# A change to a kernel

A Trainium2 kernel in raw Bass. Each change is traced through the code before it is run; then its result is given, and at the end why.

## The inputs

From the reference program:

~~~python
kernel_name = 'mk_gnn_preln_d4_gnn_r32_fa12d4'
~~~

The reference program's inputs, by name, type and shape:

~~~text
x: float32 [3125, 128]
src: int32 [100000]
dst: int32 [100000]
edge_attr_64: float32 [100000, 64]
edge_type_4: int32 [100000]
edge_weight: float32 [100000]
edge_weight1: float32 [100000, 1]
node_vec1: float32 [3125, 1]
L1_gnn_W: float32 [128, 128]
L1_gnn_att_src: float32 [8, 16]
L1_gnn_att_dst: float32 [8, 16]
L1_gnn_bias: float32 [128]
L2_gnn_W1: float32 [4, 128, 128]
L2_gnn_b1: float32 [128]
L2_gnn_W2: float32 [4, 128, 128]
L2_gnn_b2: float32 [128]
L2_gnn_W3: float32 [4, 128, 128]
L2_gnn_b3: float32 [128]
L3_gnn_Wq: float32 [128, 128]
L3_gnn_bq: float32 [128]
L3_gnn_Wk: float32 [128, 128]
L3_gnn_bk: float32 [128]
L3_gnn_Wv: float32 [128, 128]
L3_gnn_bv: float32 [128]
L3_gnn_We: float32 [64, 8]
L3_gnn_be: float32 [8]
L3_gnn_Wc1: float32 [1, 32]
L3_gnn_bc1: float32 [32]
L3_gnn_Wc2: float32 [32, 8]
L3_gnn_bc2: float32 [8]
L3_gnn_Wd1: float32 [1, 16]
L3_gnn_bd1: float32 [16]
L3_gnn_Wd2: float32 [16, 8]
L3_gnn_bd2: float32 [8]
L3_gnn_Wo: float32 [128, 128]
L3_gnn_bo: float32 [128]
L3_gnn_gamma: float32 [128]
L3_gnn_beta: float32 [128]
~~~

## The kernel

This version passes the check below. Parts that the changes do not touch are left out, as marked.

~~~python
import concourse.bass as bass
from concourse import mybir
from contextlib import ExitStack
F32 = mybir.dt.float32
I32 = mybir.dt.int32
BF16 = mybir.dt.bfloat16
ALU = mybir.AluOpType
ACT = mybir.ActivationFunctionType
AXX = mybir.AxisListType.X
P = 128
N = 3125
D = 128
W = -(-N // P)
NP = W * P
E = 100000
SB = 8
EC = -(-E // (P * 16)) * 16
TE = -(-E // P)
TILE_COLS = -(-TE // P) * P
PAD_DST = 16383
SEND = 7
SENDS = EC // SEND
HEADS = 8
C = D // HEADS
CH = 16
TILES_MIN = -(-E // P) + W
G = 4
R = 4
PSUM_BANK = 512
TG = -(-TILES_MIN // CH)
while (TG * CH) % (R * G) or TG % 3:
    TG += 1
T = TG * CH
SLOTS = T * P
# ... lines 35 to 41 stand in the diff
TT = HT + T
BLOCK = TYPES * P
SHARES = 2 * KD
SPENT = 30
BIG = 1e38
EPS = 1e-5
THETA = (0.5, 0.3, 0.2, 0.1)
class Chain:
    def __init__(self, engine, sem):
        self.engine, self.sem, self.n = engine, sem, 0
    def __call__(self, instruction):
        instruction.then_inc(self.sem, 1)
        self.n += 1
        self.engine.wait_ge(self.sem, self.n)
class Core:
    def __init__(self, nc):
        self.nc, self.held, self.spent = nc, [], []
    def sb(self, ctx, name, shape, dt=F32):
        return ctx.enter_context(self.nc.sbuf_tensor(name, shape, dt))
    def sem(self, name):
        handle = self.nc.alloc_semaphore(name=name)
        self.held[-1].append(handle)
        return handle
    def pool_dma_sems(self, name, places=R):
        return [self.nc.alloc_semaphore(name=f"{name}{h}") for h in range(places)]
def own_semaphores(stage):
    def run(k, *args, **kwargs):
        k.held.append([])
        stage(k, *args, **kwargs)
        k.spent += k.held.pop()
        if len(k.spent) >= SPENT:
            with k.nc.Block() as block:
                @block.gpsimd
                def _(pool):
                    for handle in k.spent:
                        pool.sem_clear(handle)
            for handle in k.spent:
                k.nc.release_semaphore(handle)
            k.spent = []
    return run
def in_one_block(k, *stages):
    with k.nc.Block() as block:
        engines = {"sync": block.sync, "gpsimd": block.gpsimd, "vector": block.vector,
                   "scalar": block.scalar, "tensor": block.tensor}
        for name in engines:
            bodies = [stage[name] for stage in stages if name in stage]
            if bodies:
                @engines[name]
                def _(engine):
                    for body in bodies:
                        body(engine)
def bc(ap, shape):
    return ap.to_broadcast(shape)
def windows_of(packed):
    return [packed // W ** g % W for g in range(G - 1)] + [packed // W ** (G - 1)]
def rows_in(ap):
    return ap.rearrange("(w p) c -> p w c", p=P)
@own_semaphores
def setup(k, io):
    nc = k.nc
    s_load, s_io, s_v = k.sem("x_loaded"), k.sem("iotas_made"), k.sem("setup_steps")
    s_id, s_ones = k.sem("identity_made"), k.sem("ones_made")
    with nc.Block() as block:
        @block.sync
        def _(sp):
            full = N // P
            sp.wait_ge(s_v, 1)
            sp.dma_start(k.x[:, 0:full, :], rows_in(io["x"][0:full * P, :])).then_inc(s_load, 16)
            sp.dma_start(k.x[0:N - full * P, full, :], io["x"][full * P:N, :]).then_inc(s_load, 16)
            sp.wait_ge(s_load, 32)
        @block.gpsimd
        def _(pool):
            pool.iota(k.iota[:, :], [[1, P]], base=0, channel_multiplier=0,
                      allow_small_or_imprecise_dtypes=True).then_inc(s_io, 1)
            pool.iota(k.pid[:, :], [[1, 1]], base=0, channel_multiplier=1,
                      allow_small_or_imprecise_dtypes=True).then_inc(s_io, 1)
        @block.vector
        def _(v):
            v.memset(k.x[:, :, :], 0.0).then_inc(s_v, 1)
            v.memset(k.ones[:, :], 1.0).then_inc(s_ones, 1)
# ... lines 122 to 254 left out
def pair_places(k, ctx, key, node_dst, tmp, heavy, light_key, room, room_free):
# ... lines 256 to 264 left out
    def ranks(v, step, hit, rank, posf):
# ... lines 266 to 297 left out
        levels = [(b + 1, CAPS[b] - (CAPS[b + 1] if b + 1 < KD else 0)) for b in range(KD)]
# ... lines 299 to 650 left out
def sort_and_count(k, io, edges, tiles, unsorted):
# ... lines 652 to 654 left out
    with ExitStack() as ctx:
# ... lines 656 to 674 left out
        first_i = k.sb(ctx, "first_tile", [1, W - KD + 1], I32)
        behind_i = k.sb(ctx, "behind_tile", [1, W - KD], I32)
# ... lines 677 to 709 left out
        def overflow(v, step):
            far, key_near, count = rec[:, :, 3], typ[:, :], pick[:, 0:W]
            step(v.tensor_scalar(key_near, far, KD * P - 0.5, 1000.0, ALU.is_gt, ALU.mult))
# ... lines 713 to 729 left out
        def one_hots(v, n, t, b):
# ... lines 731 to 735 left out
            v.tensor_scalar(hot_dst[:, bass.ds(place, 1), :].rearrange("p a c -> p (a c)"),
                            iota[:, bass.ds(b * P + KD * P, P)], shifted[:, 1, bass.ds(t, 1)], None, ALU.is_equal)\
                .then_inc(s_hot, 1)
        def vector(v):
# ... lines 740 to 764 left out
            step(v.tensor_copy(near_i[:, :], k.first_dst[0:1, KD:KD + 1]))
            step(v.tensor_scalar(first_i[:, :], k.first_dst[0:1, KD:W + 1], k.first_dst[0:1, KD:KD + 1], None,
                                 ALU.subtract))
            step(v.tensor_scalar(behind_i[:, :], first_i[:, 1:W - KD + 1], 1.0, None, ALU.add))
# ... lines 769 to 776 left out
            with v.Fori(0, W - KD) as b:
# ... lines 778 to 787 left out
        def scalar(act):
# ... lines 789 to 794 left out
            with act.Fori(0, W - KD) as b:
# ... lines 796 to 799 left out
                act.copy(k.deg[:, bass.ds(b + KD, 1)], k.ps[B - 1][:, banks[-1][2]:banks[-1][2] + 1]).then_inc(s_row, 1)
# ... lines 801 to 808 left out
        def tensor(pe):
# ... lines 810 to 837 left out
            with pe.Fori(0, W - KD) as b:
# ... lines 839 to 860 left out
        def sync(sp):
            attr["sync"](sp)
            sp.sem_inc(s_out, 16)
            with sp.Fori(0, W - KD) as b:
                sp.wait_ge(s_crow, (b + 2) * B)
                sp.nop(nofuse=True)
                sp.dma_start(k.counts[:, :, bass.ds(b * P + KD * P, P)].rearrange("w p d -> p w d"), crow[:, :, :])\
                    .then_inc(s_out, 16)
            sp.wait_ge(s_out, 16 * (W - KD) + 16)
# ... lines 870 to 1185 left out
                        pe.wait_ge(s_kept, w - K + 1)
                    pe.matmul(k.ps[2 + w % K][:, 0:cols], src_t[:, g % 2, u, :], weights, start=True, stop=True)\
                        .then_inc(s_mm, 1)
        def sync(sp):
            for windows in groups:
                sp.wait_ge(s_kept, windows[-1] + 1)
                to, what = store(windows[0], windows[-1] + 1)
                sp.dma_start(to, what).then_inc(s_out, 16)
            sp.wait_ge(s_out, 16 * len(groups))
        stage = {"scalar": scalar, "vector": vector, "tensor": tensor}
        if store is not None:
            stage["sync"] = sync
        in_one_block(k, stage)
@own_semaphores
def vector_steps(k, tag, steps, loads=(), stores=()):
    nc = k.nc
    s_ld, s_v, s_st = k.sem(f"{tag}_loads"), k.sem(f"{tag}_v"), k.sem(f"{tag}_stores")
    done = {}
    with nc.Block() as block:
        @block.vector
        def _(v):
            step = Chain(v, s_v)
            if loads:
                v.wait_ge(s_ld, 16 * len(loads))
            if steps is not None:
                steps(v, step)
            done["n"] = step.n
        @block.sync
        def _(sp):
            for dst, src in loads:
                sp.dma_start(dst, src).then_inc(s_ld, 16)
            if stores and steps is not None:
                sp.wait_ge(s_v, done["n"])
            for dst, src in stores:
                sp.dma_start(dst, src).then_inc(s_st, 16)
            if stores:
                sp.wait_ge(s_st, 16 * len(stores))
@own_semaphores
def split(k, tag, src, parts):
    with ExitStack() as ctx:
        rest = k.sb(ctx, f"{tag}_rest", [P, W, src.shape[2]])
        def steps(v, step):
            step(v.tensor_copy(parts[:, :, 0, :], src[:, :, :]))
            step(v.tensor_tensor(rest[:, :, :], src[:, :, :], parts[:, :, 0, :], ALU.subtract))
            step(v.tensor_copy(parts[:, :, 1, :], rest[:, :, :]))
            step(v.tensor_tensor(rest[:, :, :], rest[:, :, :], parts[:, :, 1, :], ALU.subtract))
            step(v.tensor_copy(parts[:, :, 2, :], rest[:, :, :]))
        vector_steps(k, f"{tag}_split", steps)
def loc_rows(k, ctx):
    C7 = -(-T // P)
    turned = k.sb(ctx, "loc_turned", [P, C7, P], BF16)
    beyond = k.sb(ctx, "loc_beyond", [R * G, P], BF16)
    s_tr, s_kept, s_set, s_st = (k.sem(f"loc_{name}") for name in ("turned", "kept", "beyond_set", "stored"))
    per = PSUM_BANK // P
    halves = [range(c, min(c + per, C7)) for c in range(0, C7, per)]
    wide = lambda c: min(P, T - c * P)
    def tensor(pe):
        for n, blocks in enumerate(halves):
            if n > 0:
                pe.wait_ge(s_kept, len(halves[n - 1]) * n)
            for c in blocks:
                ins = pe.transpose(k.ps[7][0:wide(c), (c - blocks[0]) * P:(c - blocks[0] + 1) * P],
                                   k.loc[:, c * P:c * P + wide(c)], k.ident[:, :])
            ins.then_inc(s_tr, 1)
    def scalar(act):
        for n, blocks in enumerate(halves):
            act.wait_ge(s_tr, n + 1)
            for c in blocks:
                act.copy(turned[0:wide(c), c, :], k.ps[7][0:wide(c), (c - blocks[0]) * P:(c - blocks[0] + 1) * P])\
                    .then_inc(s_kept, 1)
    def vector(v):
        v.memset(beyond[:, :], -1.0).then_inc(s_set, 1)
    def sync(sp):
        sp.wait_ge(s_kept, C7)
        whole = T // P
        sp.dma_start(k.loc_rows[0:whole * P, :].rearrange("(c q) e -> q c e", q=P), turned[:, 0:whole, :])\
            .then_inc(s_st, 16)
        sp.dma_start(k.loc_rows[whole * P:T, :], turned[0:T - whole * P, whole, :]).then_inc(s_st, 16)
        sp.wait_ge(s_set, 1)
        sp.dma_start(k.loc_rows[T:T + R * G, :], beyond[:, :]).then_inc(s_st, 16)
        sp.wait_ge(s_st, 48)
    return {"tensor": tensor, "scalar": scalar, "vector": vector, "sync": sync}
class PairBlocks:
    STEPS, PARTS, RING, PLACES = 2, 2 * R, 5, 4
    def __init__(self, k, ctx, edge, wide):
        self.k, self.edge, self.wide = k, edge, wide
        self.first = [sum(CAPS[:b]) for b in range(KD + 1)]
        self.near = k.sb(ctx, "pair_staged", [P, 2, S, RS])
        self.hot_w = k.sb(ctx, "pair_hot_weight", [P, self.PLACES, BLOCK])
        self.hot_d = k.sb(ctx, "pair_hot_dst", [P, self.PLACES, P])
        self.block_of = k.sb(ctx, "pair_block", [P, 2, KD, BLOCK])
        self.s_near, self.s_hot, self.s_used, self.s_kept = (
            k.sem(f"pair_{name}") for name in ("staged", "hot", "summed", "kept"))
        self.s_st = [k.sem(f"pair_stored{q}") for q in range(2)]
    def part(self, p):
        return range(p * S // self.PARTS, (p + 1) * S // self.PARTS)
    def window(self, j):
        return next(b for b in range(KD) if j < self.first[b + 1])
    def bank(self, b):
        return self.k.ps[2 + b % self.RING][:, 0:BLOCK]
    def one_hots(self, v, a, q, p):
        if p == 0:
            v.wait_ge(self.s_near, a + 1)
        for j in self.part(p):
            place = (q * S + j) % self.PLACES
            v.wait_ge(self.s_used, a * S + (j + 1))
            v.nop(nofuse=True)
            v.tensor_scalar(self.hot_w[:, place, :], self.wide[:, :], self.near[:, q, j, 1:2],
                            self.near[:, q, j, 2:3], ALU.is_equal, ALU.mult).then_inc(self.s_hot, 1)
            v.tensor_scalar(self.hot_d[:, place, :], self.k.iota[:, :], self.near[:, q, j, 3:4], None,
                            ALU.is_equal).then_inc(self.s_hot, 1)
    def sums(self, pe, a, q, p):
        for j in self.part(p):
            b, place = self.window(j), (q * S + j) % self.PLACES
            if j == self.first[b]:
                pe.wait_ge(self.s_kept, a * KD + (b + 1))
            pe.wait_ge(self.s_hot, a * (2 * S) + (2 * j + 2))
            pe.nop(nofuse=True)
            pe.matmul(self.bank(b), self.hot_d[:, place, :], self.hot_w[:, place, :], start=j == self.first[b],
                      stop=j + 1 == self.first[b + 1]).then_inc(self.s_used, 1)
    def stage(self, act, a, q):
        self.near_copy(act, self.edge[:, bass.ds(a * S, S), :], q)
    def near_copy(self, act, what, q):
        act.copy(self.near[:, q, :, :], what).then_inc(self.s_near, 1)
    def keep(self, act, a, q, p, i):
        if p == 0:
            act.wait_ge(self.s_st[q], i * 16 + 16)
        for j in self.part(p):
            b = self.window(j)
            if j + 1 == self.first[b + 1]:
                act.wait_ge(self.s_used, a * S + (self.PLACES + j + 1))
                act.nop(nofuse=True)
                act.copy(self.block_of[:, q, b, :], self.bank(b)).then_inc(self.s_kept, 1)
    def store(self, sp, a, q):
        sp.wait_ge(self.s_kept, a * KD + (self.RING + KD))
        sp.nop(nofuse=True)
        sp.dma_start(self.k.pairs[:, :, bass.ds(a, 1), :].rearrange("b p a c -> p b (a c)"),
                     self.block_of[:, q, :, :]).then_inc(self.s_st[q], 16)
def pair_keys(v, step, k, edge, wide, ctx):
    typ = k.sb(ctx, "pair_type", [P, W * S])
    for t in range(TYPES):
        step(v.tensor_scalar(wide[:, t * P:(t + 1) * P], k.iota[:, :], float(t * P), None, ALU.add))
    step(v.scalar_tensor_tensor(typ[:, :], edge[:, :, 3], -float(TYPES), edge[:, :, 0], ALU.mult, ALU.add))
    step(v.scalar_tensor_tensor(edge[:, :, 1], typ[:, :], float(P), edge[:, :, 1], ALU.mult, ALU.add))
    by_src = edge[:, :, :].rearrange("p (a s) r -> p a s r", s=S)
    step(v.scalar_tensor_tensor(by_src[:, :, :, 1], bc(k.iota[:, 0:W].unsqueeze(2), [P, W, S]), -float(P),
                                by_src[:, :, :, 1], ALU.mult, ALU.add))
    at = 0
    for b in range(KD):
        if b > 0:
            step(v.tensor_scalar(by_src[:, :, at:at + CAPS[b], 3], by_src[:, :, at:at + CAPS[b], 3], -float(b * P),
                                 None, ALU.add))
        at += CAPS[b]
@own_semaphores
def edge_rows(k, tag, table_src, cols_src, by_dst, cols_dst, consume, keep_rows=None, pick=None, beside=None):
    steps = T // (R * G)
    AHEAD = R - 1
    with ExitStack() as ctx:
        a = k.sb(ctx, f"{tag}_by_src", [P, R, G, cols_src])
        st = k.sb(ctx, f"{tag}_st", [P, R, G], I32)
        loc = k.sb(ctx, f"{tag}_loc", [P, R, G * P], BF16)
        hot_t = k.sb(ctx, f"{tag}_hot_t", [P, R, G, P], BF16)
        pairs = beside(ctx) if beside is not None else None
        s_hot, s_mm, s_done = (k.sem(f"{tag}_{name}") for name in ("hot", "by_dst_made", "consumed"))
        s_st, s_loc, s_kept = ([k.sem(f"{tag}_{name}{r}") for r in range(R)] for name in ("staged", "loc_loaded", "kept"))
        s_row = k.pool_dma_sems(f"{tag}_gathered")
        if G * cols_dst <= PSUM_BANK:
# ... lines 1353 to 1355 left out
        def over_groups(engine, body):
# ... lines 1357 to 1361 left out
            per, half = PairBlocks.STEPS, W // 2
# ... lines 1363 to 1368 left out
            for i in range(half * 2 * per, steps):
                for r in range(R):
                    p = (i - half * 2 * per) * R + r
                    body(i * R + r, r, i, (W - 1, 0, p, half, False) if p < PairBlocks.PARTS else None)
# ... lines 1373 to 1424 left out
        def tensor(pe):
            pe.sem_inc(s_mm, 1)
            if pairs is not None:
                pe.sem_inc(pairs.s_used, pairs.PLACES)
                pe.sem_inc(pairs.s_kept, pairs.RING)
# ... lines 1430 to 1444 left out
        def sync(sp):
# ... lines 1446 to 1464 left out
            else:
                for s in pairs.s_st:
                    sp.sem_inc(s, 16)
                per = PairBlocks.STEPS
# ... lines 1469 to 1653 left out
def count_product(k, tag, rows, acc, before=(), after=()):
# ... lines 1655 to 1700 left out
def near_counts(k):
    COLS, OVER = KD * P, 4
    first = [sum(CAPS[:b]) for b in range(KD + 1)]
    window = [b for b in range(KD) for _ in range(CAPS[b])]
    banks = [(c, c * PSUM_BANK, min(PSUM_BANK, COLS - c * PSUM_BANK)) for c in range(-(-COLS // PSUM_BANK))]
    B = len(banks)
    with ExitStack() as ctx:
# ... lines 1708 to 1742 left out
        def vector(v):
# ... lines 1744 to 1752 left out
            for b in range(KD):
# ... lines 1754 to 1778 left out
            v.tensor_copy(k.deg[:, 0:KD], k.ps[6][:, 0:KD]).then_inc(s_deg, 1)
# ... lines 1780 to 1789 left out
        def tensor(pe):
# ... lines 1791 to 1818 left out
            for b in range(KD):
# ... lines 1820 to 1982 left out
def layer_relational(k, io):
# ... lines 1984 to 1987 left out
    RING = 6
    groups = [range(w, min(w + U, W)) for w in range(0, W, U)]
    STEPS = KD * len(groups)
    SUPERS = T // (R * G)
    slots = list(range(len(groups) - 1, STEPS - len(groups)))
    after = [slots[n * len(slots) // SHARES] for n in range(SHARES)]
    table = nc.dram_tensor("l2_table", [NP, TYPES * D], F32).ap()
    with ExitStack() as ctx:
# ... lines 1996 to 2058 left out
        ring = k.sb(ctx, "l2_blocks", [P, RING, U * BLOCK])
# ... lines 2060 to 2067 left out
        s_ld = [k.sem(f"l2_block_loaded{q}") for q in range(RING)]
# ... lines 2069 to 2072 left out
        def sync(sp):
            def load(m):
                b, c = divmod(m % STEPS, len(groups))
                a0, a1 = groups[c][0], groups[c][-1] + 1
                if m >= RING:
                    sp.wait_ge(s_dense, m - RING + 1)
                sp.dma_start(ring[:, m % RING, 0:(a1 - a0) * BLOCK],
                             k.pairs[b, :, a0:a1, :].rearrange("p a c -> p (a c)")).then_inc(s_ld[m % RING], 16)
            for m in range(RING):
                load(m)
            for r in range(ROUNDS):
# ... lines 2084 to 2087 left out
                for m in range(r * STEPS + RING, min((r + 1) * STEPS + RING, ROUNDS * STEPS)):
# ... lines 2089 to 2115 left out
        def vector(v):
            step = Chain(v, s_up)
            for r in range(ROUNDS):
# ... lines 2119 to 2126 left out
                for c, windows in enumerate(groups):
# ... lines 2128 to 2130 left out
                    v.wait_ge(s_dense, (r + 1) * STEPS - len(groups) + c + 1)
# ... lines 2132 to 2142 left out
        def tensor(pe):
# ... lines 2144 to 2146 left out
            for r in range(ROUNDS):
# ... lines 2148 to 2156 left out
                def dense(i):
                    m = r * STEPS + i
                    b, c = divmod(i, len(groups))
                    n = len(groups[c])
                    pe.wait_ge(s_ld[m % RING], 16 * (m // RING + 1))
                    blocks = ring[:, m % RING, :].rearrange("p (a t s) -> p a t s", t=TYPES, s=P)
                    for t in range(TYPES):
                        ins = pe.matmul(k.ps[c][:, 0:n * P].rearrange("p (a s) -> p a s", s=P),
                                        rows[:, b, t * D:(t + 1) * D], blocks[:, 0:n, t, :],
                                        start=b == 0 and t == 0, stop=b == KD - 1 and t == TYPES - 1)
# ... lines 2167 to 2181 left out
                for i in range(STEPS):
# ... lines 2183 to 2315 left out
def program(nc, io, out):
    with ExitStack() as ctx:
        k = Core(nc)
        k.psum = ctx.enter_context(nc.psum_tensor("psum", [P, 8 * PSUM_BANK], F32))
# ... lines 2320 to 2327 left out
        k.before = k.sb(ctx, "before", [P, P])
# ... lines 2329 to 2347 left out
        k.pairs = nc.dram_tensor("pair_blocks", [KD, P, W, BLOCK], F32).ap()
# ... lines 2349 to 2389 left out
~~~

## The check

Each version is built for the chip and then run in the instruction-level simulator with its race detector on. The run must end, and the outputs must be finite and agree with the reference within bounds. A version can fail by a data race, a semaphore race, a deadlock, NaN or inf, wrong values, a read of memory that it has not written, or a refusal by the build. The simulator fills memory that was never written with NaN and refuses most reads of bytes that still belong to an earlier tile.

## Change 1, to the kernel above

~~~diff
--- before.py
+++ after.py
@@ -35,7 +35,7 @@
 L = TG * P
 RS = 4
 TYPES = 4
-CAPS = (7, 3, 2, 2, 2, 2, 1, 1, 1, 1)
+CAPS = (7, 3, 2, 2, 2, 2, 1, 1, 1, 1, 1, 1)
 KD = len(CAPS)
 S = sum(CAPS)
 HT = -(-W * S // CH) * CH
~~~

### Trace

1. The diff has one hunk. `CAPS` gains two ones. `KD` goes 10→12, `S` 22→24, `HT` from ceil(550/16)·16 = 560 to 608, and `SHARES` 20→24. The DRAM `pairs` array, `block_of`, `near`, the sort loops over `W - KD`, the near-count banks, the layer-2 `STEPS` and the pair PSUM ring all follow.

2. Does the far range still fit? W = ceil(3125/128) = 25, so `Fori(0, W - KD)` makes 13 trips instead of 15. The last slice is `b * P + KD * P` = 12·128 + 1536 = 3072, ending at 3200 = NP. `first_i` has W−KD+1 = 14 columns and reads `first_dst[0:1, KD:W + 1]`, also 14 wide. The sync wait becomes 16·13+16, matching 13 stores and one `sem_inc`. This closes.

3. Do the near-count banks overflow? `COLS` = 12·128 = 1536, giving banks of 512, 512 and 512 columns where the last was 256. B stays 3. `k.deg[:, 0:KD]` reads 12 columns of `ps[6]`. The printed part holds; its matmul lines are left out.

4. Layer 2: `ring` is indexed by the global m in both `load` and `dense`, `m % RING` with threshold `16 * (m // RING + 1)`. RING = 6 therefore need not divide `STEPS`. The PSUM bank is `k.ps[c]`, independent of KD. `U` is in omitted lines, but the formula closes for any group count.

5. Edge schedule: TILES_MIN = 782+25 = 807, TG = 51, T = 816, steps = 51. half = 12, so 48 steps serve 24 windows and the last 3 steps carry p = 0..11, of which 8 are used. `part(p)` now gives 3 slots each, 0..2 through 21..23. All are covered.

6. One-hot ring: `place = (q * S + j) % 4`. With S = 24 a second window starts at place 0, and 24 is a multiple of 4, so reuse is every 4 products. `s_used >= a*24 + j + 1`, starting from 4 credits, means product n−4 is complete. For a=1, j=0 the wait is 25, so 21 products (0..20) are done, and place 0 was last read by product 20. This closes exactly.

7. PSUM ring: `bank(b)` is `ps[2 + b % 5]`, and the PE waits `s_kept >= a * KD + (b + 1)` with 5 initial credits. Is bank reuse always five windows apart?
   - a=0, b=0..4: waits 1..5, met by the credits.
   - a=0, b=5: wait 6, so copy 0 is done; bank ps[2] was last read by copy 0. Correct.
   - a=0, b=10: wait 11, so copies 0..5 are done; ps[2] was last read by copy 5. Correct.
   - a=0, b=11: ps[3], wait 12, copies 0..6. Correct.
   - a=1, b=0: wait 13, so 8 copies (0..7) are done. The bank is ps[2], last used by b=10 of a=0, whose copy is number 10.
   With KD = 10 the previous occupant was number 5 and the wait of 11 covered it. With 12 it no longer does.

8. Does another wait order copy 10 before that matmul? `s_hot >= 50` leads to DVE, which waited `s_used >= 25` (products 0..20) and `s_near >= 2`. Product 22 feeds b=10, and `s_used` says nothing about ScalarE. `s_near` comes from ScalarE's `stage` for a=1. It would order the copy only if staging followed the final `keep`. Those call sites are left out. `near` has two places by q, which allows staging ahead of the previous window's end. The store's full `s_kept` wait is on sync and does not hold the PE.

9. Consequence: the a=1, b=0 matmul with `start=True` may write ps[2] while ScalarE still reads b=10 there. The Trainium skill's PSUM page says a TensorE write and a ScalarE read in one bank and quadrant collide, with no arbitration. At a=1, b=1 it recurs on ps[3]: wait 14 covers copies 0..8, while the occupant is copy 11. The mismatch repeats at a=2 and onward through a=24.

10. Space: `block_of` grows from 2·10·2048 = 40960 to 49152 bytes per partition, and `near` by 64 bytes. Other KD-sized buffers are left out, so no total can be formed; a refusal remains possible.

11. Weighing: the bank ring has lost its divisibility by five, and its credit wait misses the last two copies of each window. Only an unseen staging order could hide this. The forecast is a PSUM data race, with lack of SBUF space as the second possibility.

Verdict before the run: it fails with a data race (chance of passing: 9 in 100).

### Result

The version failed with a data race.

~~~text
PsumBankConflict: PSUM bank conflict (core 0): PE WRITE(psum) and the earlier Activation READ(psum) both use PSUM bank 2, partitions 0-31, and nothing orders them: the earlier instruction is Activation instruction #449 and engine PE is only synchronized with Activation instructions through #445.
Prior Instruction I-18696 : ACT TensorCopy out=[dt.float32@pair_block_set+5120:[[12288, 128], [1, 512]]] in=[dt.float32@psum_set+1024:[[4096, 128], [1, 512]]]  update:S[pair_kept]++1
Current Instruction I-20182 :  PE Matmult out=[dt.float32@psum_set+1024:[[4096, 128], [1, 512]]] in=[dt.float32@pair_hot_weight_set:[[2048, 128], [1, 512]], dt.float32@pair_hot_dst_set:[[512, 128], [1, 128]]] start_tensor_calc=True stop_tensor_calc=False tile_size=(128, 128) tile_position=(0, 0)  update:S[pair_summed]++1
~~~

## Trying a fix

Steps 7 and 9 found it. PSUM offset 1024 is `ps[2]`; `pair_block_set+5120` is q=0, b=10 (10·512). The PE write is a=1, b=0, reading place 0, ordered only through Activation #445, not #449. `RING` must divide the new `KD` of 12.

~~~diff
--- before.py
+++ after.py
@@ -1267,5 +1267,5 @@
     return {"tensor": tensor, "scalar": scalar, "vector": vector, "sync": sync}
 class PairBlocks:
-    STEPS, PARTS, RING, PLACES = 2, 2 * R, 5, 4
+    STEPS, PARTS, RING, PLACES = 2, 2 * R, 4, 4
     def __init__(self, k, ctx, edge, wide):
         self.k, self.edge, self.wide = k, edge, wide
~~~

With four banks, a=1, b=0 waits for 13 with 4 credits, so copies 0..8 are done, and copy 8 was the last on `ps[2]`. Every window repeats this, and the credits and the store's wait follow `RING`. Less slack could deadlock, but window 11 needs copy 7, whose products end in part 6, a part earlier. Later stages, not necessarily reached yet, may hide another fault in left-out lines; that is the larger risk. Chance of passing: 86 in 100.

The patched version passed the check.

The run confirms that four banks close the conflict and that no deadlock follows in the simulator; the patched version was not run on a chip. The patch cures the fault and keeps all twelve windows. It gives up `ps[6]` in the pair ring, so TensorE may open one window fewer ahead of the copies. "must divide" is too strong: it holds for `bank` and the `s_kept` waits as written, and choosing the bank by the global number `a * KD + b` would agree with the credits too, but `k.ps` is indexed in Python, so doing that through `k.ps` needs an `a` known when the kernel is built, and the loop that supplies `a` is left out. The forecast's deadlock clause rests partly on left-out call sites of `keep`.

## Why change 1 failed

The deciding rule is the code's own credit arithmetic: a wait that counts copies globally protects a bank only if the bank's last occupant is among the copies counted. Before the change, `KD` = 10 was a multiple of the five banks, so position in the window list and global count agreed. By the Trainium skill's PSUM page, a TensorE write against a ScalarE read in one bank and quadrant raises an error and gives wrong data. On a chip the two could meet whenever ScalarE lags; that was not run.

The trace in hindsight. The forecast was right, by the real cause. Step 7 decided it, and its count recounts correctly. Step 9 named the very bank, and its second pair on ps[3] recounts too: wait 14 proves copies 0..8, occupant 11. One clause is false: step 1 lists the pair PSUM ring among the things that follow `KD`, but `RING` is the literal 5 and does not change, which is the fault that steps 7 and 11 then find.

Step 8 rested on left-out call sites of `stage`. The message settles that doubt, since nothing ordered the copy before the matmul. The space doubt in step 10 is settled as well: the failing version was built and simulated, and the patched version keeps the same `KD` and `block_of`. What steps 3 and 4 found to hold depended partly on omitted lines, and the patched version shows no fault there in the simulator.

To carry over. When a change alters the number of windows per round, check that a ring indexed by the position within the round still divides that number if its credit wait counts globally; compare the proven copy with the bank's last occupant at the first reuse in the next round.
